# A change to a kernel

A Trainium2 kernel in raw Bass. Each change is traced through the code before it is run; then its result is given, and at the end why.

## The inputs

From the reference program:

~~~python
kernel_name = 'mk_macaron_d1_jaxref_r8_b66e17'
~~~

The reference program's inputs, by name, type and shape:

~~~text
L0_attn_x: float32 [4, 512, 128]
L0_attn_ln1_g: float32 [128]
L0_attn_ln1_b: float32 [128]
L0_attn_wq: float32 [128, 128]
L0_attn_wk: float32 [128, 128]
L0_attn_wv: float32 [128, 128]
L0_attn_wo: float32 [128, 128]
L0_attn_ln2_g: float32 [128]
L0_attn_ln2_b: float32 [128]
L0_attn_w1: float32 [128, 512]
L0_attn_w2: float32 [512, 128]
L0_ffn_router_W: float32 [128, 8]
L0_ffn_router_b: float32 [8]
L0_ffn_W1: float32 [8, 128, 512]
L0_ffn_b1: float32 [8, 512]
L0_ffn_W2: float32 [8, 512, 128]
L0_ffn_b2: float32 [8, 128]
~~~

## The kernel

This version passes the check below. Parts that the changes do not touch are left out, as marked.

~~~python
import numpy as np
import concourse.bass as bass
from concourse import mybir
from contextlib import ExitStack
P = 128
D = 128
B = 4
S = 512
TOK = B * S
T = TOK // P
GT = S // P
NG = T // GT
NE = 8
# ... lines 14 to 19 left out
NT = (TOK + NE * (P - 1)) // P
NV = NG * NE
TPE = TOK // P
TPE_BITS = TPE.bit_length() - 1
# ... lines 24 to 26 left out
PARTS = 2
NV1 = PARTS * NE
SURE = (TOK - S - NE * (P - 1) + P - 1) // P
CODES = NE * TPE + 1
ALIGNED = 32
MEAN_AT, RSTD_AT, TOK_AT, LG_AT = D, D + 1, D + 2, D + 4
PW = LG_AT + NE
# ... lines 34 to 36 left out
FIRST = 3
# ... lines 38 to 40 left out
DEEP = 4
# ... lines 42 to 48 left out
EPS = 1e-5
MAGIC = 1.5 * 2.0 ** 23
# ... lines 51 to 54 left out
def macaron_kernel(nc, x_d, g1_d, b1_d, wq_d, wk_d, wv_d, wo_d, g2_d, b2_d, w1_d, w2_d,
                   rw_d, rb_d, ew1_d, eb1_d, ew2_d, eb2_d, out_d):
    f32, bf16, f16 = mybir.dt.float32, mybir.dt.bfloat16, mybir.dt.float16
    i16, i32, u32 = mybir.dt.int16, mybir.dt.int32, mybir.dt.uint32
# ... lines 59 to 69 left out
    with ctx:
        def sb(name, shape, dt=f32):
            return ctx.enter_context(nc.sbuf_tensor(name, shape, dt))
# ... lines 73 to 82 left out
        avar = sb("avar", [P, T, 2])
        alog = sb("alog", [P, T, 2])
        aguess = sb("aguess", [P, T, 2])
        astep = sb("astep", [P, GT, 2])
# ... lines 87 to 100 left out
        ones_bf = sb("ones_bf", [P, P], bf16)
        before = sb("before", [P, P], bf16)
# ... lines 103 to 106 left out
        tileid = sb("tileid", [P, NT])
        token1 = sb("token1", [P, T])
        mhalf = sb("mhalf", [P, GT, 2])
        sel_end = sb("sel_end", [NV, NG, NE])
# ... lines 111 to 114 left out
        whole1 = sb("whole1", [1, NV1])
        ecapb = sb("ecapb", [P, GT, NE], bf16)
        ones_v = sb("ones_v", [NV, P])
# ... lines 118 to 123 left out
        oh = sb("oh", [P, T, NE], bf16)
        psum_e = sb("psum_e", [P, T])
        gate = sb("gate", [P, T])
        eid = sb("eid", [P, NT], i32)
        codei = sb("codei", [P, NT], i32)
# ... lines 129 to 133 left out
        hits = sb("hits", [P, 1])
        sums = sb("sums", [P, NG, NE])
# ... lines 136 to 145 left out
        ewc_own = sb("ewc_own", [P, UNROLL, CW])
        xT = sb("xT", [D, RING, P])
        hT = sb("hT", [P, RING, F])
        ysb = sb("ysb", [P, NT, D])
        Yg = xnT
        pay = sb("pay", [P, T, PW])
        ohsum = sb("ohsum", [P, NE], bf16)
        posu1 = sb("posu1", [P, T], u32)
# ... lines 154 to 159 stand in the diff
        h1 = sb("h1", [P, 2, GT, D])
        h1T = sb("h1T", [D, 2, S])
        eqrq = sb("eqrq", [D, 2, 2, S])
        eq, rq = eqrq[:, 0, :, :], eqrq[:, 1, :, :]
        Xp = eqrq[:, :, :, :].rearrange("p a b s -> p (a b s)")[:, 0:UNROLL * PW].rearrange("p (u w) -> p u w", w=PW)
        phiq = sb("phiq", [D, 2, S])
        ek = sb("ek", [P, 2, GT, D])
# ... lines 167 to 177 left out
        bank = [ctx.enter_context(nc.psum_tensor(f"bank{i}", [P, 512], f32)) for i in range(8)]
# ... lines 179 to 188 left out
        dve_chain = sem("dve_chain")
# ... lines 190 to 194 left out
        rstd_ready = sem("rstd_ready")
# ... lines 196 to 209 left out
        hits_ps = sem("hits_ps")
        hits_ready = sem("hits_ready")
        counts_ps = sem("counts_ps")
        tcol_ready = sem("tcol_ready")
        steps_ps = sem("steps_ps")
        inv_ready = sem("inv_ready")
        code_ps = sem("code_ps")
# ... lines 217 to 237 left out
        a_var = sem("a_var")
        a_log = sem("a_log")
        a_guess = sem("a_guess")
# ... lines 241 to 271 left out
        w2_ps = sem("w2_ps")
        x3_ready = sem("x3_ready")
# ... lines 274 to 281 left out
        list_ready = sem("list_ready")
        codes_ready = sem("codes_ready")
# ... lines 284 to 293 left out
        LN = [(kind, b) for kind in ("m0", "l", "m1") for b in range(B)]
        LN_AT = {k: i + 1 for i, k in enumerate(LN)}
# ... lines 296 to 301 left out
        def load_list(eng, table, most):
            return nc.values_load_multi_w_load_instructions(
                table, [eng.engine], min_val=0, max_val=most,
                skip_runtime_bounds_check_because="the engine that makes the table clamps all of it to this range")[1]
# ... lines 306 to 324 left out
        def ups_before_down(m, k):
            first = k + 2 if m == 0 and k > DEEP else k + 1
# ... lines 327 to 331 left out
        def row_bank(b, j):
            if b + 2 < B:
                return bank[6 + b % 2]
            return bank[((6, 7, 2, 4), (7, 6, 1, 3))[b - (B - 2)][j]]
# ... lines 336 to 339 left out
        def _(sp):
            for g in range(NG):
                sp.dma_start(x[:, g * GT:(g + 1) * GT, :], x_v[:, g, :, :]).then_inc(x_in[g], 16)
            sp.dma_start(rb[:, :], rb_d.unsqueeze(0).broadcast_to([P, NE])).then_inc(rb_in, 16)
            sp.dma_start(eb1r[:, :], eb1_d.rearrange("e (c p) -> (e c) p", p=P)).then_inc(eb_in, 16)
            sp.dma_start(ew[:, :, B2_AT:W2_AT], eb2_d.unsqueeze(0).broadcast_to([P, NE, D])).then_inc(ew_in, 16)
            sp.dma_start(ew[:, :, W1_AT:W1_AT + F], ew1_d.rearrange("e p f -> p e f")).then_inc(ew_in, 16)
            load_w2(sp, range(NE - W2_BY_ACT))
# ... lines 348 to 351 left out
            def load_weights(t, e):
                sp.dma_start(ewc[t.ahead], ew[:, bass.ds(e, 1), 0:CW].squeeze(1)).then_inc(ewc_in[t.ahead], 16)
            def store_slots(k):
                sp.dma_start(slot_scr_v[:, k, :], ysb[:, k, :]).then_inc(y_stored[group_of(k)], 16)
            sp.wait_ge(whole_ready, 1)
            codes = load_list(sp, codei[0:1, 0:NT], NE * TPE - 1)
            sp.wait_ge(ew_in, 16 * 2)
            sp.wait_ge(ebias_ready, 1)
            for k in range(NT):
                t = Tile(k)
                if k == 1:
                    sp.wait_ge(g_in[0], 16)
                if k >= FIRST:
                    sp.wait_ge(xg_T, max(1, k - LEAD))
                if k >= UNROLL:
                    sp.wait_ge(y_ready, 1 + k - UNROLL)
                    store_slots(k - UNROLL)
                load_weights(t, expert_of(codes[k]))
            for n, k in enumerate(range(NT - UNROLL, NT)):
                sp.wait_ge(y_ready, 1 + k)
                store_slots(k)
                for out, src in attention_weights[2 * n:2 * n + 2]:
                    sp.dma_start(out, src).then_inc(w_in if n < 4 else ffw_in, 16)
            sp.wait_ge(fill_ready, FILL_PARTS)
            sp.wait_ge(yb_in[NG - 1], 16 * GT)
            for at in range(0, FILL, T * D):
# ... lines 378 to 388 stand in the diff
                if k == FIRST + 1:
                    for g in range(NG):
                        sp.wait_ge(scattered[g], 16 * GT)
                    for n in range(SURE, UNROLL):
                        load_rows(sp, Tile(n), codes[n])
                if k >= UNROLL:
                    sp.wait_ge(out_done[t.ahead], 16 * t.round)
                    load_rows(sp, t, codes[k])
                    sp.wait_ge(o_ready, 1 + k - UNROLL)
                sp.wait_ge(xg_T, NT + max(1, k - LEAD))
                load_weights(t, expert_of(codes[k]))
            for u in range(UNROLL):
                sp.wait_ge(out_done[u], 16 * uses(u))
        @block.gpsimd
        def _(pool):
            chain = [0]
            def link(ins):
                chain[0] += 1
                ins.then_inc(pool_chain, 1)
                pool.wait_ge(pool_chain, chain[0])
            g = nc.gpsimd
            g.memset(ident[:, :], 0.0).then_inc(pool_chain, 1)
            g.memset(ones_bf[:, :], 1.0).then_inc(pool_chain, 1)
# ... lines 412 to 415 left out
            g.memset(sel_end[:, :, :], 1.0).then_inc(pool_chain, 1)
# ... lines 417 to 419 left out
            g.memset(add_step[:, 1:2], float(TPE)).then_inc(pool_chain, 1)
            g.memset(ones_v[:, :], 1.0).then_inc(pool_chain, 1)
            g.memset(whole[:, :], (P - 1.0) / P - 0.498046875).then_inc(pool_chain, 1)
            g.memset(whole1[:, NE:NV1], -0.498046875).then_inc(pool_chain, 1)
            g.memset(whole1[:, 0:NE], (P - 1.0) / P - 0.498046875).then_inc(pool_chain, 1)
# ... lines 425 to 451 left out
            def first_rstd(n):
# ... lines 453 to 455 left out
                g.tensor_tensor(out=rstd[:, ts, 0:1], in0=vin[:, n % 2, :, 0:1], in1=mhalf[:, :, 0:1], op=ALU.pow
                                ).then_inc(rstd_ready, 1)
            def normaliser(at):
                kind, n = LN[at]
                pool.wait_ge(stats_ready, at + 1)
                a, ts = at % 2, slice(n * GT, (n + 1) * GT)
                v = pay[:, ts, RSTD_AT:RSTD_AT + 1] if kind == "m1" else mv[:, ts, 1:2]
                g.tensor_scalar(vin[:, a, :, 0:1], v, 1.0, EPS, ALU.mult, ALU.add).then_inc(pool_chain, 1)
                chain[0] += 1
                if kind == "m1":
                    pool.wait_ge(pool_chain, chain[0])
                    g.tensor_tensor(out=v, in0=vin[:, a, :, 0:1], in1=mhalf[:, :, 0:1], op=ALU.pow).then_inc(rstd_ready, 1)
                    return
                if kind == "l":
                    g.tensor_scalar(nmean[:, a, :, :], mv[:, ts, 0:1], -1.0, None, ALU.mult).then_inc(pool_chain, 1)
                    chain[0] += 1
                    pool.wait_ge(pool_chain, chain[0])
                    link(g.tensor_tensor(out=rstd[:, ts, 0:1], in0=vin[:, a, :, 0:1], in1=mhalf[:, :, 0:1], op=ALU.pow))
                    g.tensor_tensor(out=shift[:, ts, 0:1], in0=rstd[:, ts, 0:1], in1=nmean[:, a, :, :],
                                    op=ALU.mult).then_inc(rstd_ready, 1)
                    return
                pool.wait_ge(pool_chain, chain[0])
                g.tensor_tensor(out=rstd[:, ts, 0:1], in0=vin[:, a, :, 0:1], in1=mhalf[:, :, 0:1], op=ALU.pow
                                ).then_inc(rstd_ready, 1)
# ... lines 480 to 509 left out
            g.memset(pay[:, :, TOK_AT + 1:LG_AT], 0.0).then_inc(pay_ready, 1)
# ... lines 511 to 552 left out
            def second_rows(b):
                pool.wait_ge(rstd_ready, LN_AT["l", b])
# ... lines 555 to 558 left out
                for t in range(b * GT, (b + 1) * GT):
                    last = g.tensor_scalar(h1[:, b % 2, t % GT, :], xi[:, t, :], rstd[:, t, 0:1], shift[:, t, 0:1],
                                           ALU.mult, ALU.add)
                last.then_inc(h2_by_pool, 1)
            def residuals(b):
# ... lines 564 to 567 left out
                g.tensor_tensor(out=xi[:, b * GT:(b + 1) * GT, :], in0=xi[:, b * GT:(b + 1) * GT, :],
                                in1=x[:, b * GT:(b + 1) * GT, :], op=ALU.add).then_inc(res_ready, 1)
            def scatter_rows(b, part=range(GT)):
                pool.wait_ge(pos_ready, b + 1)
                for j in part:
                    t = b * GT + j
                    g.indirect_dma_start(out=row_scr, out_offset=bass.IndirectOffsetOnAxis(ap=posu1[:, t:t + 1], axis=0),
                                         in_=pay[:, t, :], in_offset=None).then_inc(scattered[b], 16)
# ... lines 576 to 584 left out
            for b in range(B):
# ... lines 586 to 588 left out
            g.tensor_scalar(gb[:, 2:4], gb[:, 2:4], 10.0, None, ALU.mult).then_inc(gb_ready, 1)
            first_rows(2)
            g.tensor_scalar(ew[:, :, B1_AT:W2_AT], ew[:, :, B1_AT:W2_AT], 0.5, None, ALU.mult).then_inc(b2_halved, 1)
            first_rows(3)
            normaliser(LN_AT["l", 0] - 1)
            second_rows(0)
            normaliser(LN_AT["l", 1] - 1)
            residuals(0)
            normaliser(LN_AT["l", 2] - 1)
            second_rows(2)
            residuals(1)
            normaliser(LN_AT["l", 3] - 1)
            residuals(2)
# ... lines 602 to 613 stand in the diff
            A = nc.scalar.activation
            def take_xn(m, g):
                act.wait_ge(xnT_ps, m * NG + g + 1)
                A(xnT[:, g * GT:(g + 1) * GT, :], bank[xn_bank(m, g)][:, :], ACT.Copy).then_inc(xnT_ready, 1)
            def take_last_xn():
                for n, bk in enumerate((0, 4)):
                    act.wait_ge(xnT_ps, 2 * NG + n)
                    A(xnT[:, T - GT + 2 * n:T - GT + 2 * n + 2, :], bank[bk][:, 2 * n * P:(2 * n + 2) * P], ACT.Copy
                      ).then_inc(xnT_ready, 1)
            def exponentials():
                act.wait_ge(lg_ready, picks(0))
                A(ex[:, :, :], lg[:, :, :], ACT.Exp).then_inc(ex_ready, 1)
            def chances(k):
                t = Tile(k)
                act.wait_ge(xp_in[t.ahead], 16 * (1 + t.round))
                A(ex1[:, t.ahead, :], Xp[:, t.ahead, LG_AT:PW], ACT.Exp).then_inc(ex1_ready, 1)
            def experts(m):
                for k in range(NT):
# ... lines 632 to 634 left out
                    for c in range(FC):
                        if k + 1 == NT and c % 2 == 0:
                            act.wait_ge(last_ps, m * FC // 2 + 1 + c // 2)
                        last = A(hT[:, t.slot, c * P:(c + 1) * P], up_bank(k, c)[:, c * P:(c + 1) * P],
                                 ACT.Relu, scale=0.5 if m else 1.0, bias=ewc[t.ahead][:, B1_AT + c:B1_AT + c + 1])
# ... lines 640 to 646 left out
            def normal1(b, part=range(GT)):
                act.wait_ge(a_ready, b + 1)
                for j in part:
                    t = b * GT + j
                    last = A(h1[:, b % 2, j, :], x[:, t, :], ACT.Identity, scale=rstd[:, t, 1:2], bias=shift[:, t, 1:2])
                if part[-1] == (GT // 2 if b == 0 else GT) - 1:
                    last.then_inc(h1_ready, 1)
            def guess_rstd(b):
                ts = slice(b * GT, (b + 1) * GT)
                act.wait_ge(a_var, 2 * (b + 1))
# ... lines 657 to 662 stand in the diff
                    last = A(xn[:, t, :], x[:, t, :], ACT.Identity, scale=rstd[:, t, 0:1], bias=shift[:, t, 0:1])
                last.then_inc(xn_ready, 1)
            def store_xn(g):
                if g == POOL_ROWS:
                    act.wait_ge(xn_by_pool, 1)
                else:
                    act.wait_ge(xn_ready, 1 + g - (g > POOL_ROWS))
                act.dma_start(xn_scr_v[:, g, :, :], xn[:, g * GT:(g + 1) * GT, :]).then_inc(xn_stored[g], 16)
            def row_hits():
                act.wait_ge(const_ready, 12)
                act.wait_ge(rf_ready, 1)
                for n, t in enumerate(range(T - ROWS_BY_ACT, T)):
                    last = A(off_row[:, n, :], rowid[:, :], ACT.Abs, scale=-1.0, bias=rf[:, t:t + 1])
                last.then_inc(off_ready, 1)
                act.wait_ge(off_ready, 1)
                for n, t in enumerate(range(T - ROWS_BY_ACT, T)):
                    A(inr[:, t, :], off_row[:, n, :], ACT.Relu, scale=minus_token1[:, t:t + 1], bias=token1[:, t:t + 1]
                      ).then_inc(inr_by_act, 1)
            act.dma_start(rw[:, :], rw_d).then_inc(rw_in, 16)
            nc.scalar.preload_act_table_set("natural_log_exp_and_others")
# ... lines 683 to 697 left out
            def norm1(b):
                act.wait_ge(h1T_ps, b + 1)
                A(h1T[:, b % 2, :], bank[0][:, :], ACT.Identity, scale=gb[:, 0:1], bias=gb[:, 1:2]
                  ).then_inc(h1T_ready, 1)
            def attention_input(b):
                act.wait_ge(a_ready, b + 1)
                for t in range(b * GT, (b + 1) * GT):
                    last = A(xi[:, t, :], x[:, t, :], ACT.Identity, scale=rstd[:, t, 0:1], bias=shift[:, t, 0:1])
                last.then_inc(xi_ready, 1)
            def take_kv(b):
# ... lines 708 to 710 left out
                A(rk[:, s, :, :], bank[3][:, :].rearrange("p (t d) -> p t d", d=D), ACT.Relu).then_inc(k_out, 1)
                act.wait_ge(v_ps, b + 1)
                A(vx[:, s, :, 0:D], bank[4][:, :].rearrange("p (t d) -> p t d", d=D), ACT.Copy).then_inc(v_out, 1)
            def take_q(b, attention=None):
# ... lines 715 to 719 left out
                A(rq[:, s, :], bank[2][:, :], ACT.Relu).then_inc(q_out, 1)
            def normal2(b):
                act.wait_ge(rstd_ready, LN_AT["l", b])
# ... lines 723 to 731 left out
            def lookup(b, chunks=range(FC)):
                for c in chunks:
                    act.wait_ge(level_ready, b * FC + c + 1)
                    A(actT[:, b % 2, c, :], level[:, c, :], ACT.Gelu_apprx_tanh, scale=0.1).then_inc(act_ready, 1)
            def take_att(b):
                act.wait_ge(attT_ps, b + 1)
                A(attT[:, b % 2, :], bank[1][:, :], ACT.Copy).then_inc(attT_ready, 1)
# ... lines 739 to 764 left out
            normal2(3)
            lookup(1, range(2))
            norm2(2)
            lookup(1, range(2, FC))
            norm2(3)
            lookup(2, range(2))
            take_xn(1, 0)
            lookup(2, range(2, FC))
# ... lines 773 to 783 stand in the diff
                load_rows(act, Tile(k), codes[k])
            experts(1)
        @block.tensor
        def _(pe):
            mm = nc.tensor.matmul
            def keep_warm(n):
                for _ in range(n):
                    mm(bank[2][:, :], ones_bf[:, :], bc(ones_bf[:, :].unsqueeze(1), [P, 4, P]), start=True, stop=True)
            pe.wait_ge(const_ready, 2)
            keep_warm(5)
            def turn_xn(m, g):
                if m == 0:
                    pe.wait_ge(x_in[g], 16)
                else:
                    pe.wait_ge(h2T_ready, B)
                if g >= 2 - m:
                    pe.wait_ge(xnT_ready, m * NG + g - 1 + m)
                for j in range(GT):
# ... lines 802 to 804 left out
                    last = nc.tensor.transpose(bank[xn_bank(m, g)][:, j * P:(j + 1) * P],
                                               pay[:, t, 0:D] if m else x[:, t, :], ident[:, :])
                last.then_inc(xnT_ps, 1)
            def turn_last(j):
                pe.wait_ge(x3_ready, x3_count(B - 1, j))
                if j == 0:
                    pe.wait_ge(xnT_ready, 2 * NG - 1)
                turned = nc.tensor.transpose(bank[0 if j < 2 else 4][:, j * P:(j + 1) * P],
                                             pay[:, T - GT + j, 0:D], ident[:, :])
                if j % 2 == 1:
                    turned.then_inc(xnT_ps, 1)
            def logits_last(n):
                pe.wait_ge(xnT_ready, 2 * NG + n)
                if n == 0:
                    pe.wait_ge(pos_ready, NG - 1)
                for j in range(2 * n, 2 * n + 2):
                    last = mm(bank[5][:, j * NE:(j + 1) * NE], xnT[:, T - GT + j, :], rwc[:, :], start=True, stop=True)
                if n == 1:
                    last.then_inc(logits_ps, 1)
            def logits(m, g):
# ... lines 825 to 829 left out
                for j in range(GT):
                    last = mm(bank[logits_bank(m, g)][:, (at + j) * NE:(at + j + 1) * NE], xnT[:, g * GT + j, :], rwc[:, :], start=True, stop=True)
                last.then_inc(logits_ps, 1)
            def ranks():
# ... lines 834 to 836 left out
                mm(bank[5][0:NV, 0:1], whole[:, :], ones_v[0:1, 0:1], start=True, stop=False, skip_group_check=True)
                mm(bank[5][0:NV, 2:4], ident[0:NV, 0:NV], add_step[:, :], start=False, stop=False, skip_group_check=True)
                def spread(t):
                    return mm(R[:, (t + 1) * NE:T * NE], ones_bf[:, :], bc(oh[:, t, :].unsqueeze(1), [P, T - 1 - t, NE]),
                              start=False, stop=t == T - 2, skip_group_check=True)
                mm(R[:, 0:T * NE], ones_bf[0:1, :], bc(ecapb[0:1, 0, :].unsqueeze(1), [1, T, NE]),
                   start=True, stop=False, skip_group_check=True)
                mm(R[:, 0:PICKED * NE], before[:, :], oh[:, 0:PICKED, :], start=False, stop=False, skip_group_check=True)
                for t in range(PICKED):
                    spread(t)
                keep_warm(1)
                pe.wait_ge(oh_ready, picks(0))
                mm(bank[4][:, 4:5], oh[:, :, :].rearrange("p t e -> p (t e)"), ones_bf[:, 0:1], start=True, stop=True
                   ).then_inc(hits_ps, 1)
                mm(bank[6][:, 0:NT], ones_v[0:1, :], tileid[0:1, :], start=True, stop=False, skip_group_check=True)
                mm(R[:, PICKED * NE:T * NE], before[:, :], oh[:, PICKED:T, :], start=False, stop=False,
                   skip_group_check=True)
# ... lines 854 to 856 left out
                pe.wait_ge(hits_ready, 1)
                mm(bank[5][0:NV, 0:1], sums[:, :, :].rearrange("p g e -> p (g e)"), hits[:, :], start=False, stop=True,
                   skip_group_check=True).then_inc(counts_ps, 1)
# ... lines 860 to 862 left out
            def tile_list():
                pe.wait_ge(tcol_ready, 1)
                mm(bank[5][0:NV, 2:3], sel_end[:, :, :].rearrange("v g e -> v (g e)"), tcol[:, :],
                   start=False, stop=True, skip_group_check=True)
                mm(bank[5][0:NV, 3:4], sel_step[:, :, :].rearrange("v g e -> v (g e)"), tcol[:, :],
                   start=False, stop=True, skip_group_check=True).then_inc(steps_ps, 1)
                keep_warm(1)
                pe.wait_ge(inv_ready, 1)
                mm(bank[6][:, 0:NT], ones_v[0:NV - 1, :], inv[0:NV - 1, :], start=False, stop=True,
                   skip_group_check=True).then_inc(code_ps, 1)
            def ranks1(b):
                ts = slice(b * GT, (b + 1) * GT)
                R = bank[5][:, GT * NE:2 * GT * NE]
                if b == NG - 1:
                    mm(bank[4][0:NV1, 0:1], whole1[:, :], ones_v[0:1, 0:1], start=True, stop=False, skip_group_check=True)
                    mm(bank[4][0:NV1, 2:4], ident[0:NV1, 0:NV1], add_step[0:NV1, :], start=False, stop=False,
                       skip_group_check=True)
                    mm(bank[6][:, 0:NT], ones_v[0:1, :], tileid[0:1, :], start=True, stop=False, skip_group_check=True)
# ... lines 881 to 886 stand in the diff
                mm(R, ones_bf[0:1, :], ecapb[0:1, :, :], start=True, stop=False, skip_group_check=True)
                mm(R, before[:, :], oh[:, ts, :], start=False, stop=False, skip_group_check=True)
                if b >= 1:
                    pe.wait_ge(ohsum_ready, b)
                    mm(R, ones_bf[:, :], bc(ohsum[:, :].unsqueeze(1), [P, GT, NE]), start=False, stop=False,
                       skip_group_check=True)
                for j in range(GT - 1):
                    last = mm(R[:, (j + 1) * NE:GT * NE], ones_bf[:, :],
# ... lines 895 to 913 stand in the diff
                pe.wait_ge(inq_ready, 1)
                for t in range(T):
                    if t < T - ROWS_BY_ACT - ROWS_BY_POOL:
                        pe.wait_ge(inr_ready, t + 1)
                    elif t < T - ROWS_BY_ACT:
                        pe.wait_ge(inr_by_pool, t + 1 - (T - ROWS_BY_ACT - ROWS_BY_POOL))
                    else:
                        pe.wait_ge(inr_by_act, t + 1 - (T - ROWS_BY_ACT))
                    last = mm(bank[4][:, 0:NT], inr[:, t, :], inq[:, t, :], start=t == 0, stop=t == T - 1)
# ... lines 923 to 929 left out
            def experts(m, e):
# ... lines 931 to 937 left out
                def up(k):
# ... lines 939 to 941 left out
                    for c in range(FC):
                        last = mm(up_bank(k, c)[:, c * P:(c + 1) * P], ewc[t.ahead][:, c * P:(c + 1) * P],
# ... lines 944 to 973 left out
            mm(bank[4][:, 0:NE], avg[:, :], rw[:, :], start=True, stop=True).then_inc(rwmean_ps, 1)
# ... lines 975 to 1014 left out
            def queries(b):
                if b >= 1:
                    pe.wait_ge(q_out, b)
                mm(bank[2][:, :], wq[:, :], h1T[:, b % 2, :], start=True, stop=True).then_inc(q_ps, 1)
# ... lines 1019 to 1066 left out
            def down2(b):
                if b >= 2:
                    pe.wait_ge(x3_ready, x3_count(B - 2, GT - 1) if b + 1 == B else x3_count(b - 2, GT - 1))
                pe.wait_ge(act_ready, (b + 1) * FC)
                for j in range(GT):
                    if j == 1 and b >= 1:
                        logits(1, b - 1)
                    if j == GT - 1 and b >= 1:
                        ranks1(b - 1)
                        if b + 1 == B:
                            turn_last(0)
                            turn_last(1)
                    if b + 2 == B and j >= 2:
                        pe.wait_ge(level_ready, (B - 1) * FC + (1, 3)[j - 2])
                    for c in range(FC):
                        last = mm(row_bank(b, j)[:, j * P:(j + 1) * P], actT[:, b % 2, c, j * P:(j + 1) * P],
                                  w2[:, c, :], start=c == 0, stop=c == FC - 1)
                    if j + 1 == GT or b + 2 >= B:
                        last.then_inc(w2_ps, 1)
            for b in range(B):
# ... lines 1087 to 1091 left out
                else:
# ... lines 1093 to 1095 left out
                    if b + 1 < B:
# ... lines 1097 to 1101 left out
            turn_att(B - 1)
            turn2(1)
            project(B - 1)
            up2(0, range(3, FC))
            up2(1)
            turn2(2)
            down2(0)
            turn2(3)
            for b in range(1, B):
                if b + 1 < B:
# ... lines 1112 to 1130 stand in the diff
            chain = [0]
            v = nc.vector
            def link(ins):
                chain[0] += 1
                ins.then_inc(dve_chain, 1)
                dve.wait_ge(dve_chain, chain[0])
            def later(ins):
                chain[0] += 1
                ins.then_inc(dve_chain, 1)
                return chain[0]
            def statistics(kind, n, src, at=mv):
                for j in range(GT):
                    last = v.bn_stats(stat[:, j, :], src[:, n * GT + j, :])
                link(last)
# ... lines 1145 to 1147 left out
                dve.wait_ge(stats_ready, LN_AT[kind, n])
            def pick(m, g, n=1):
                ts, nt = slice(g * GT, (g + n) * GT), n * GT
                lg_at = pay[:, ts, LG_AT:PW] if m else lg[:, ts, :]
                scale = pay[:, ts, RSTD_AT:RSTD_AT + 1] if m else rstd[:, ts, 0:1]
                dve.wait_ge(logits_ps, m * NG + g + n)
                dve.wait_ge(rstd_ready, LN_AT[f"m{m}", g + n - 1])
                link(v.tensor_tensor(out=lg_at,
                                     in0=bank[logits_bank(m, g)][:, 0:nt * NE].rearrange("p (t e) -> p t e", e=NE),
                                     in1=bc(scale, [P, nt, NE]), op=ALU.mult))
                link(v.tensor_tensor(out=lg_at, in0=lg_at,
                                     in1=bc(rb[:, :].unsqueeze(1), [P, nt, NE]), op=ALU.add))
                link(v.tensor_reduce(lmax[:, ts], lg_at, AX, ALU.max))
                v.tensor_tensor(out=lg_at, in0=lg_at, in1=bc(lmax[:, ts].unsqueeze(2), [P, nt, NE]),
                                op=ALU.subtract).then_inc(lg_ready, 1)
# ... lines 1163 to 1165 left out
                link(v.scalar_tensor_tensor(out=key[:, ts, :], in0=lg_at, scalar=0.0,
                                            in1=bc(prefer[:, :].unsqueeze(1), [P, nt, NE]),
                                            op0=ALU.is_ge, op1=ALU.mult))
                link(v.tensor_reduce(kmax[:, ts], key[:, ts, :], AX, ALU.max))
                v.tensor_tensor(out=oh[:, ts, :], in0=key[:, ts, :], in1=bc(kmax[:, ts].unsqueeze(2), [P, nt, NE]),
# ... lines 1171 to 1176 left out
            def row_hits(tiles):
                for t in tiles:
                    v.tensor_scalar(inr[:, t, :], rowid[:, :], rf[:, t:t + 1], token1[:, t:t + 1],
                                    ALU.is_equal, ALU.mult).then_inc(inr_ready, 1)
            def first_shift(g):
                ts = slice(g * GT, (g + 1) * GT)
                dve.wait_ge(rstd_ready, g + 1)
                v.scalar_tensor_tensor(out=shift[:, ts, 0:1], in0=rstd[:, ts, 0:1], scalar=-1.0, in1=mv[:, ts, 0:1],
                                       op0=ALU.mult, op1=ALU.mult).then_inc(shift_ready, 1)
            def list_sources():
                dve.wait_ge(src_ps, 1)
                v.tensor_scalar(srcu[:, :], bank[4][:, 0:NT], 1.0, 0.0, ALU.subtract, ALU.max).then_inc(src_ready, 1)
            def route():
                dve.wait_ge(oh_ready, picks(0))
                dve.wait_ge(const_ready, 11)
                dve.wait_ge(hits_ps, 1)
                v.tensor_copy(hits[:, :], bank[4][:, 4:5]).then_inc(hits_ready, 1)
                dve.wait_ge(counts_ps, 1)
                v.tensor_scalar(tcol[:, :], bank[5][0:NV, 0:1], MAGIC, MAGIC, ALU.add, ALU.subtract).then_inc(tcol_ready, 1)
                dve.wait_ge(rank_ps, 1)
                R = bank[3]
                link(v.tensor_tensor(out=v3[:, :, :], in0=R[:, 0:T * NE].rearrange("p (t e) -> p t e", e=NE),
                                     in1=oh[:, :, :], op=ALU.mult))
                pos_done = later(v.tensor_reduce(pos[:, :], v3[:, :, :], AX, ALU.add))
                dve.wait_ge(steps_ps, 1)
                v.tensor_scalar(inv[:, :], tileid[0:NV, :], bank[5][0:NV, 2:3], bank[5][0:NV, 3:4], ALU.is_ge, ALU.mult
                                ).then_inc(inv_ready, 1)
                dve.wait_ge(dve_chain, pos_done)
                link(v.tensor_scalar(qf[:, :], pos[:, :], 1.0 / P, -0.498046875, ALU.mult, ALU.add))
                qf_done = later(v.tensor_scalar(qf[:, :], qf[:, :], MAGIC, MAGIC, ALU.add, ALU.subtract))
                dve.wait_ge(dve_chain, qf_done)
                v.scalar_tensor_tensor(out=rf[:, :], in0=qf[:, :], scalar=-float(P), in1=pos[:, :],
                                       op0=ALU.mult, op1=ALU.add).then_inc(rf_ready, 1)
                dve.wait_ge(rf_ready, 1)
                row_hits(range(2))
                dve.wait_ge(code_ps, 1)
                v.tensor_scalar(codei[:, :], bank[6][:, 0:NT], NE * TPE - 1.0, None, ALU.min).then_inc(whole_ready, 1)
                dve.wait_ge(whole_ready, 1)
                v.tensor_scalar(eid[:, :], codei[:, :], TPE_BITS, None, ALU.arith_shift_right).then_inc(eid_ready, 1)
# ... lines 1216 to 1219 left out
                link(v.tensor_tensor(out=kq[:, :, :], in0=inq[:, :, :], in1=bc(tileid[:, :].unsqueeze(1), [P, T, NT]),
                                     op=ALU.mult))
                link(v.tensor_reduce(ktok[:, :], kq[:, :, :], AX, ALU.add))
                v.scalar_tensor_tensor(out=posu[:, :], in0=ktok[:, :], scalar=float(P), in1=rf[:, :],
                                       op0=ALU.mult, op1=ALU.add).then_inc(posu_ready, 1)
                gates()
            def place(b):
                ts = slice(b * GT, (b + 1) * GT)
                R = bank[5][:, GT * NE:2 * GT * NE].rearrange("p (t e) -> p t e", e=NE)
                dve.wait_ge(rank1_ps, b + 1)
                link(v.tensor_tensor(out=v3[:, ts, :], in0=R, in1=oh[:, ts, :], op=ALU.mult))
                with nc.allow_low_precision(reason="a sum of one whole number below 2 to the 14 and zeros"):
                    v.tensor_reduce(posu1[:, ts], v3[:, ts, :], AX, ALU.add).then_inc(pos_ready, 1)
                if b + 1 < NG:
                    with nc.allow_low_precision(reason="sums of up to 16 ones"):
# ... lines 1235 to 1251 stand in the diff
                    t = Tile(k)
                    dve.wait_ge(xg_T, m * NT + 1 + t.k)
                    v.tensor_copy(xT[:, t.slot, :], bank[t.parity][:, 0:P]).then_inc(xT_ready, 1)
                def take_y(k):
                    t = Tile(k)
                    dve.wait_ge(y_ps, m * NT + 1 + t.k)
                    if m == 0:
                        v.tensor_tensor(out=ysb[:, t.k, :], in0=bank[4 + t.parity][:, 0:D],
                                        in1=ewc[t.ahead][:, B2_AT:W2_AT], op=ALU.add).then_inc(y_ready, 1)
                    else:
                        dve.wait_ge(dve_chain, rest_done[k])
                        v.scalar_tensor_tensor(out=ysb[:, k, :], in0=bank[4 + t.parity][:, 0:D],
                                               scalar=gate1[:, k:k + 1], in1=ysb[:, k, :], op0=ALU.mult, op1=ALU.add
                                               ).then_inc(o_ready, 1)
                def normal(k):
# ... lines 1267 to 1270 left out
                    v.tensor_scalar(Xg[:, t.ahead, :], Xp[:, t.ahead, 0:D], Xp[:, t.ahead, MEAN_AT:MEAN_AT + 1],
                                    Xp[:, t.ahead, RSTD_AT:RSTD_AT + 1], ALU.subtract, ALU.mult).then_inc(xg_ready, 1)
                rest_done = {}
                def rest_of_rows(k):
                    t = Tile(k)
                    dve.wait_ge(ex1_ready, k + 1)
                    link(v.tensor_reduce(sum1[:, k:k + 1], ex1[:, t.ahead, :], AX, ALU.add))
                    link(v.reciprocal(gate1[:, k:k + 1], sum1[:, k:k + 1]))
                    rest_done[k] = later(v.scalar_tensor_tensor(
                        out=ysb[:, k, :], in0=ewc[t.ahead][:, B2_AT:W2_AT], scalar=gate1[:, k:k + 1],
                        in1=Xp[:, t.ahead, 0:D], op0=ALU.mult, op1=ALU.add))
# ... lines 1282 to 1315 left out
            def first_variances(b):
# ... lines 1317 to 1320 left out
                v.tensor_scalar(avar[:, ts, 0:1], mv[:, ts, 1:2], 1.0, EPS, ALU.mult, ALU.add).then_inc(a_var, 1)
                v.tensor_scalar(avar[:, ts, 1:2], mv[:, ts, 1:2], 1.0 + EPS, EPS * EPS, ALU.mult, ALU.add).then_inc(a_var, 1)
# ... lines 1323 to 1327 left out
            def finish_rstd(b):
                ts = slice(b * GT, (b + 1) * GT)
                dve.wait_ge(a_guess, b + 1)
# ... lines 1331 to 1335 left out
                v.scalar_tensor_tensor(out=shift[:, ts, :], in0=rstd[:, ts, :], scalar=-1.0,
                                       in1=bc(mv[:, ts, 0:1], [P, GT, 2]), op0=ALU.mult, op1=ALU.mult).then_inc(a_ready, 1)
# ... lines 1338 to 1356 left out
            v.tensor_scalar(sums[:, :, :], sums[:, :, :], 1.0 / P, None, ALU.mult).then_inc(sums_ready, 1)
# ... lines 1358 to 1360 left out
            v.tensor_tensor(out=rwc[:, :], in0=rw[:, :], in1=bank[4][:, 0:NE], op=ALU.subtract).then_inc(rwc_ready, 1)
# ... lines 1362 to 1375 left out
            def phi(dst, e, r, done):
                v.scalar_tensor_tensor(out=dst, in0=e, scalar=1.0, in1=r, op0=ALU.min, op1=ALU.add).then_inc(done, 1)
# ... lines 1378 to 1466 left out
            for b in range(B - 2):
# ... lines 1468 to 1473 left out
                v.tensor_tensor(out=pay[:, b * GT:(b + 1) * GT, 0:D],
                                in0=bank[6 + b % 2][:, :].rearrange("p (t d) -> p t d", d=D),
                                in1=xi[:, b * GT:(b + 1) * GT, :], op=ALU.add).then_inc(x3_ready, 1)
                dve.wait_ge(x3_ready, b + 1)
                statistics("m1", b, pay[:, :, 0:D], pay[:, :, MEAN_AT:RSTD_AT + 1])
            def row_tile(b, j):
                t = b * GT + j
                dve.wait_ge(w2_ps, x3_count(b, j))
                v.tensor_tensor(out=pay[:, t, 0:D], in0=row_bank(b, j)[:, j * P:(j + 1) * P], in1=xi[:, t, :], op=ALU.add
                                ).then_inc(x3_ready, 1)
                dve.wait_ge(x3_ready, x3_count(b, j))
                return later(v.bn_stats(stat[:, j, :], pay[:, t, 0:D]))
            def row_statistics(b, stats_done):
                dve.wait_ge(dve_chain, stats_done)
                for j in range(GT):
                    last = v.bn_aggr(pay[:, b * GT + j, MEAN_AT:RSTD_AT + 1], stat[:, j, :])
                last.then_inc(stats_ready, 1)
                dve.wait_ge(stats_ready, LN_AT["m1", b])
            quantise(B - 1)
            dve.wait_ge(res_ready, B - 1)
            row_tile(B - 2, 0)
            pick(1, NG - 3)
            row_tile(B - 2, 1)
# ... lines 1497 to 1509 stand in the diff
            list_tiles()
            experts(1)
_INS = ['L0_attn_x', 'L0_attn_ln1_g', 'L0_attn_ln1_b', 'L0_attn_wq', 'L0_attn_wk', 'L0_attn_wv', 'L0_attn_wo',
        'L0_attn_ln2_g', 'L0_attn_ln2_b', 'L0_attn_w1', 'L0_attn_w2', 'L0_ffn_router_W', 'L0_ffn_router_b',
        'L0_ffn_W1', 'L0_ffn_b1', 'L0_ffn_W2', 'L0_ffn_b2']
_OUTS = [((B, S, D), 'float32')]
def kernel(**inputs):
# ... lines 1517 to 1533 left out
~~~

## The check

Each version is built for the chip and then run in the instruction-level simulator with its race detector on. The run must end, and the outputs must be finite and agree with the reference within bounds. A version can fail by a data race, a semaphore race, a deadlock, NaN or inf, wrong values, a read of memory that it has not written, or a refusal by the build. The simulator fills memory that was never written with NaN and refuses most reads of bytes that still belong to an earlier tile.

## Change 1, to the kernel above

~~~diff
--- before.py
+++ after.py
@@ -154,6 +154,11 @@
         tcol1 = sb("tcol1", [NV1, 1])
         inv1 = sb("inv1", [NV1, NT])
         lists = sb("lists", [P, 2, ALIGNED], i32)
+        first_lists = sb("first_lists", [NE, 2, ALIGNED], i32)
+        hits_a = sb("hits_a", [P, 1])
+        tcol_a = sb("tcol_a", [NE, 1])
+        step_a = sb("step_a", [NE, 1])
+        inv_a = sb("inv_a", [NE, SURE])
         ex1 = sb("ex1", [P, UNROLL, NE])
         sum1 = sb("sum1", [P, NT])
         gate1 = sb("gate1", [P, NT])
@@ -378,11 +383,11 @@
                 n = min(T * D, FILL - at)
                 sp.dma_start(row_fill_v[:, at:at + n], xn[:, :, :].rearrange("p t d -> p (t d)")[:, 0:n]).then_inc(fill_done, 16)
             sp.wait_ge(list_ready, 1)
-            first = load_list(sp, lists[0:1, 1, 0:FIRST], NE - 1)
+            first = load_list(sp, first_lists[0:1, 1, 0:FIRST], NE - 1)
             sp.wait_ge(b2_halved, 1)
             for k in range(FIRST):
                 load_weights(Tile(k), first[k])
-            sp.wait_ge(codes_ready, 1)
+            sp.wait_ge(codes_ready, 2)
             codes = load_list(sp, lists[0:1, 0, 0:NT], CODES - 1)
             for k in range(FIRST, NT):
                 t = Tile(k)
@@ -602,12 +607,11 @@
             normaliser(LN_AT["m1", 0] - 1)
             residuals(B - 1)
             pool.wait_ge(fill_done, 16 * len(range(0, FILL, T * D)))
+            scatter_rows(0, range(GT // 2))
+            normaliser(LN_AT["m1", 1] - 1)
+            scatter_rows(0, range(GT // 2, GT))
             for b in range(1, B):
-                ahead_of = GT // 2 if b + 1 < B else 1
-                scatter_rows(b - 1, range(ahead_of))
-                normaliser(LN_AT["m1", b] - 1)
-                scatter_rows(b - 1, range(ahead_of, GT))
-            scatter_rows(B - 1)
+                scatter_rows(b)
             store_rows()
         @block.scalar
         def _(act):
@@ -657,6 +661,12 @@
                 A(alog[:, ts, :], avar[:, ts, :], ACT.Ln).then_inc(a_log, 1)
                 act.wait_ge(a_log, b + 1)
                 A(aguess[:, ts, :], alog[:, ts, :], ACT.Exp, scale=-0.5).then_inc(a_guess, 1)
+            def guess_last(b):
+                ts = slice(b * GT, (b + 1) * GT)
+                act.wait_ge(a_var, 2 * B + 1 + b - (B - 2))
+                A(alog[:, ts, 0:1], avar[:, ts, 0:1], ACT.Ln).then_inc(a_log, 1)
+                act.wait_ge(a_log, B + 1 + b - (B - 2))
+                A(aguess[:, ts, 0:1], alog[:, ts, 0:1], ACT.Exp, scale=-0.5).then_inc(a_guess, 1)
             def renormalise(g):
                 act.wait_ge(shift_ready, g + 1)
                 for t in range(g * GT, (g + 1) * GT):
@@ -773,11 +783,13 @@
             lookup(3, range(2))
             take_xn(1, 1)
             lookup(3, range(2, FC))
+            nc.scalar.preload_act_table_set("natural_log_exp_and_others")
             take_xn(1, 2)
+            guess_last(B - 2)
             take_last_xn()
-            nc.scalar.preload_act_table(ACT.Exp)
+            guess_last(B - 1)
             act.wait_ge(codes_ready, 1)
-            codes = load_list(act, lists[0:1, 0, 0:SURE], CODES - 1)
+            codes = load_list(act, first_lists[0:1, 0, 0:SURE], CODES - 1)
             for g in range(NG - 1):
                 act.wait_ge(scattered[g], 16 * GT)
             for k in range(SURE):
@@ -881,6 +893,9 @@
                 pe.wait_ge(oh_ready, picks(1, b))
                 if b == 0:
                     pe.wait_ge(pay_ready, 2)
+                if b == NG - 2:
+                    mm(bank[7][0:(b + 1) * GT * NE, 0:1], oh[:, 0:(b + 1) * GT, :].rearrange("p t e -> p (t e)"),
+                       ones_bf[:, 0:1], start=True, stop=True, skip_group_check=True).then_inc(hits_ps, 1)
                 if b == NG - 1:
                     mm(bank[6][:, NT:NT + 1], oh[:, :, :].rearrange("p t e -> p (t e)"), ones_bf[:, 0:1],
                        start=False, stop=True, skip_group_check=True).then_inc(hits_ps, 1)
@@ -895,19 +910,35 @@
                               bc(oh[:, b * GT + j, :].unsqueeze(1), [P, GT - 1 - j, NE]),
                               start=False, stop=j == GT - 2, skip_group_check=True)
                 last.then_inc(rank1_ps, 1)
+            def first_counts():
+                rows = (NG - 1) * GT * NE
+                pe.wait_ge(hits_ready, 2)
+                mm(bank[7][0:NE, 2:3], whole1[:, NE:NV1], ones_v[0:1, 0:1], start=False, stop=False, skip_group_check=True)
+                mm(bank[7][0:NE, 8:8 + SURE], ones_v[0:1, 0:NE], tileid[0:1, 0:SURE], start=False, stop=False,
+                   skip_group_check=True)
+                mm(bank[7][0:NE, 2:3], sums[0:rows, 1, :], hits_a[0:rows, :], start=False, stop=True, skip_group_check=True
+                   ).then_inc(counts_ps, 1)
+            def first_ends():
+                pe.wait_ge(tcol_ready, 2)
+                mm(bank[7][0:NE, 4:5], sel_end[0:NE, NG - 1, :], tcol_a[:, :], start=False, stop=True, skip_group_check=True
+                   ).then_inc(steps_ps, 1)
+            def first_codes():
+                pe.wait_ge(inv_ready, 2)
+                mm(bank[7][0:NE, 8:8 + SURE], ones_v[0:NE, 0:NE], inv_a[:, :], start=False, stop=True, skip_group_check=True
+                   ).then_inc(code_ps, 1)
             def tile_list1():
                 first = NG - PARTS
-                pe.wait_ge(hits_ready, 2)
+                pe.wait_ge(hits_ready, 3)
                 mm(bank[4][0:NV1, 0:1], sums[:, 0:PARTS, :].rearrange("p g e -> p (g e)"), hits[:, :],
                    start=False, stop=True, skip_group_check=True).then_inc(counts_ps, 1)
                 keep_warm(2)
-                pe.wait_ge(tcol_ready, 2)
+                pe.wait_ge(tcol_ready, 3)
                 mm(bank[4][0:NV1, 2:3], sel_end[0:NV1, first:NG, :].rearrange("v g e -> v (g e)"), tcol1[:, :],
                    start=False, stop=True, skip_group_check=True)
                 mm(bank[4][0:NV1, 3:4], sel_step[0:NV1, first:NG, :].rearrange("v g e -> v (g e)"), tcol1[:, :],
                    start=False, stop=True, skip_group_check=True).then_inc(steps_ps, 1)
                 keep_warm(2)
-                pe.wait_ge(inv_ready, 2)
+                pe.wait_ge(inv_ready, 3)
                 mm(bank[6][:, 0:NT], ones_v[0:NV1 - 1, :], inv1[0:NV1 - 1, :], start=False, stop=True,
                    skip_group_check=True).then_inc(code_ps, 1)
             def sources():
@@ -1112,19 +1143,23 @@
                     up2(b + 1)
                 turn_xn(1, b - 1)
                 down2(b)
+            first_counts()
             turn_last(2)
             logits_last(0)
-            keep_warm(1)
+            first_ends()
             turn_last(3)
+            keep_warm(3)
+            first_codes()
+            logits_last(1)
+            keep_warm(2)
+            pe.wait_ge(list_ready, 1)
+            e = load_list(pe, first_lists[0:1, 1, 0:SURE], NE - 1)
             keep_warm(4)
-            logits_last(1)
-            keep_warm(8)
             ranks1(NG - 1)
             tile_list1()
-            keep_warm(10)
-            pe.wait_ge(list_ready, 1)
-            e = load_list(pe, lists[0:1, 1, 0:NT], NE - 1)
-            keep_warm(9)
+            keep_warm(3)
+            pe.wait_ge(list_ready, 2)
+            e = e + load_list(pe, lists[0:1, 1, 0:NT - SURE], NE - 1)
             experts(1, e)
         @block.vector
         def _(dve):
@@ -1235,17 +1270,51 @@
                         v.tensor_reduce(ohsum[:, :], oh[:, 0:(b + 1) * GT, :].rearrange("p t e -> p e t"), AX, ALU.add
                                         ).then_inc(ohsum_ready, 1)
             def take_hits():
+                dve.wait_ge(hits_ps, 3)
+                v.tensor_copy(hits[:, :], bank[6][:, NT:NT + 1]).then_inc(hits_ready, 1)
+            def first_hits():
+                rows = (NG - 1) * GT * NE
                 dve.wait_ge(hits_ps, 2)
-                v.tensor_copy(hits[:, :], bank[6][:, NT:NT + 1]).then_inc(hits_ready, 1)
+                v.tensor_copy(hits_a[0:rows, :], bank[7][0:rows, 0:1]).then_inc(hits_ready, 1)
+            def first_tiles():
+                dve.wait_ge(counts_ps, 2)
+                v.tensor_scalar(tcol_a[:, :], bank[7][0:NE, 2:3], MAGIC, MAGIC, ALU.add, ALU.subtract).then_inc(tcol_ready, 1)
+                dve.wait_ge(tcol_ready, 2)
+                return later(v.tensor_scalar(step_a[:, :], tcol_a[:, :], -1.0, float(TPE), ALU.mult, ALU.add))
+            def first_steps(step_done):
+                dve.wait_ge(dve_chain, step_done)
+                dve.wait_ge(steps_ps, 2)
+                v.tensor_scalar(inv_a[:, :], tileid[0:NE, 0:SURE], bank[7][0:NE, 4:5], step_a[:, 0:1], ALU.is_ge, ALU.mult
+                                ).then_inc(inv_ready, 1)
+            def first_list():
+                dve.wait_ge(code_ps, 2)
+                v.tensor_scalar(first_lists[0:NE, 0, 0:SURE], bank[7][0:NE, 8:8 + SURE], NE * TPE - 1.0, None, ALU.min
+                                ).then_inc(codes_ready, 1)
+                dve.wait_ge(codes_ready, 1)
+                v.tensor_scalar(first_lists[0:NE, 1, 0:SURE], first_lists[0:NE, 0, 0:SURE], TPE_BITS, None, ALU.arith_shift_right
+                                ).then_inc(list_ready, 1)
+            def variances(b):
+                ts = slice(b * GT, (b + 1) * GT)
+                v.tensor_scalar(avar[:, ts, 0:1], pay[:, ts, RSTD_AT:RSTD_AT + 1], 1.0, EPS, ALU.mult, ALU.add
+                                ).then_inc(a_var, 1)
+            def deviations(b):
+                ts = slice(b * GT, (b + 1) * GT)
+                dve.wait_ge(a_guess, B + 1 + b - (B - 2))
+                link(v.scalar_tensor_tensor(out=astep[:, :, 0:1], in0=aguess[:, ts, 0:1], scalar=-0.5, in1=aguess[:, ts, 0:1],
+                                            op0=ALU.mult, op1=ALU.mult))
+                link(v.tensor_tensor(out=astep[:, :, 0:1], in0=astep[:, :, 0:1], in1=avar[:, ts, 0:1], op=ALU.mult))
+                v.scalar_tensor_tensor(out=pay[:, ts, RSTD_AT:RSTD_AT + 1], in0=astep[:, :, 0:1], scalar=1.5,
+                                       in1=aguess[:, ts, 0:1], op0=ALU.add, op1=ALU.mult).then_inc(rstd_ready, 1)
             def list_tiles():
-                dve.wait_ge(counts_ps, 2)
+                dve.wait_ge(counts_ps, 3)
                 v.tensor_scalar(tcol1[:, :], bank[4][0:NV1, 0:1], MAGIC, MAGIC, ALU.add, ALU.subtract).then_inc(tcol_ready, 1)
-                dve.wait_ge(steps_ps, 2)
+                dve.wait_ge(steps_ps, 3)
                 v.tensor_scalar(inv1[:, :], tileid[0:NV1, :], bank[4][0:NV1, 2:3], bank[4][0:NV1, 3:4], ALU.is_ge, ALU.mult
                                 ).then_inc(inv_ready, 1)
-                dve.wait_ge(code_ps, 2)
+                dve.wait_ge(code_ps, 3)
                 link(v.tensor_scalar(codei[:, :], bank[6][:, 0:NT], NE * TPE - 1.0, None, ALU.min))
-                v.tensor_scalar(lists[:, 1, 0:NT], codei[:, :], TPE_BITS, None, ALU.arith_shift_right).then_inc(list_ready, 1)
+                v.tensor_scalar(lists[:, 1, 0:NT - SURE], codei[:, SURE:NT], TPE_BITS, None, ALU.arith_shift_right
+                                ).then_inc(list_ready, 1)
                 v.tensor_scalar(lists[:, 0, 0:NT], bank[6][:, 0:NT], CODES - 1.0, None, ALU.min).then_inc(codes_ready, 1)
             def experts(m):
                 def take_x(k):
@@ -1497,13 +1566,21 @@
             row_tile(B - 2, 2)
             place(NG - 3)
             row_statistics(B - 2, row_tile(B - 2, 3))
+            variances(B - 2)
             dve.wait_ge(res_ready, B)
             row_tile(B - 1, 0)
+            deviations(B - 2)
             pick(1, NG - 2)
             row_tile(B - 1, 1)
+            first_hits()
             place(NG - 2)
             row_tile(B - 1, 2)
+            step_done = first_tiles()
             row_statistics(B - 1, row_tile(B - 1, 3))
+            variances(B - 1)
+            first_steps(step_done)
+            first_list()
+            deviations(B - 1)
             pick(1, NG - 1)
             take_hits()
             place(NG - 1)
~~~

### Trace

1. Hunks in order.
 - Buffers: `first_lists` [8,2,32] i32, `hits_a`, `tcol_a`, `step_a`, `inv_a` [8,5].
 - SP: `first` now comes from `first_lists`; codes wait for `codes_ready` 2.
 - Pool: `normaliser` for m1 groups 2 and 3 is gone; scatters run whole per group.
 - ACT: `guess_last` on `a_var`, `a_log`, `a_guess`; the table preload moves ahead of `take_xn(1, 2)`; ACT codes come from `first_lists`.
 - PE: an early hits matmul in `bank[7]`; `first_counts`, `first_ends`, `first_codes`; `tile_list1` thresholds become 3; two list loads.
 - DVE: `first_hits`, `first_tiles`, `first_steps`, `first_list`, `variances`, `deviations`; `list_tiles` thresholds become 3 and its expert list is shifted by SURE.

2. Constants: T=16, GT=4, NG=4, NE=8, NT=3064//128=23, NV1=16. SURE=(2048-512-1016+127)//128=5. The first three groups have 1536 tokens, so at least 520 lie in full tiles, that is 5 full tiles. `hits_a` uses rows=3*4*8=96, which matches `oh[:, 0:12, :]`, M=96.

3. Does the partial list equal the head of the full list? `whole1[:, NE:NV1]` is -0.498, so columns 8..15 (part 1) round down, while part 0 rounds up. Part 1 is thus the full-tile count over the earlier groups, and `sums[0:rows, 1, :]` is the same part. At 127/128-0.498=0.494 rounding gives 0, a floor. Ends need a triangle v<=e. The code then is k + sum over passed experts of (16 - count), and `step_a` = -tcol+16 gives exactly that. The fill of `sel_end`, `sums` and `add_step` is left out. The full program orders part 0 rows against output NG-1, the last output row being excluded by `inv1[0:NV1 - 1]`, which agrees with `sel_end[0:NE, NG - 1]` being the triangle. Expert 7's end is at least 5, so k<=4 never passes it.

4. Does the hits matmul clobber `bank[7]`? `row_bank(3,0)` is bank 7, columns 0:128, written in `down2(3)` before `ranks1(2)` at j=3. `ranks1(2)` waits `oh_ready` for pick(1,2), and DVE runs `row_tile(B - 1, 0)` with its `x3_ready` wait before that pick. The read is over. `row_bank(2,1)` in bank 7 was read earlier still.

5. Written bits: `start=True` with M=96 clears the bits of bank 7 in quadrants 0..2, as the Trainium skill's PSUM page states. Column 2 is then overwritten by the floor term and added to by the counts; column 4 is overwritten once; columns 8:13 get tileid, then add the inv sum. No other printed start lands in bank 7 between: `keep_warm` uses bank 2, `turn_last` 0 and 4, `logits_last` 5. `up_bank` for experts is left out, but experts come after `list_ready` 2, later than `first_list`'s read.

6. Bank collisions on 7: `first_hits` reads after hits_ps 2, and PE returns after hits_ready 2. `first_tiles` reads after counts_ps 2, PE returns after tcol_ready 2. `first_steps` reads after steps_ps 2, PE returns after inv_ready 2. `first_list` reads after code_ps 2. Each handover is strict, so neither overlap nor RAW is open. `keep_warm` in bank 2: row (2,2) was read before `row_tile(3,0)`.

7. Counts: hits_ps 1 (ranks), 2 (ranks1(2)), 3 (ranks1(3)); `take_hits` waits 3. hits_ready, counts_ps, tcol_ready, steps_ps, inv_ready and code_ps each rise 1,2,3. list_ready 1 and codes_ready 1 come from `first_list`, 2 from `list_tiles`. a_var stood at 2*4=8, then 9 and 10; a_guess and a_log at 4, then 5 and 6. The waits 2*B+1 and B+1 match if the first pass ran for all four groups; `normal1` and `attention_input` wait a_ready b+1, which needs it.

8. `rstd_ready` now has two writers. Could DVE's increment stand in for Pool's tenth? m1 values are 9..12. `pick(1, NG - 3)` on DVE waits 10 before `deviations(B - 2)` adds 11. So Pool is finished, and `deviations(B - 1)` makes 12. The only printed late waiters are the picks.

9. Deadlock, walked through. PE: turn_xn(1,2), down2(3) j=0, logits(1,2), j=1, j=2, ranks1(2). ranks1(2) needs pick(1,2), which needs deviations(2), needing a_guess 5. ACT does take_xn(1,2), whose transposes are already issued, then guess_last(2), needing a_var 9 from `variances(B - 2)` before `row_tile(3,0)`. Closed. turn_last(1) needs row (3,1), after pick(1,2); met. Then j=3 is issued, and `first_counts` needs hits_ready 2, given after ranks1(2). DVE `place(2)` has rank1_ps 3, row (3,2) follows, and `first_tiles` needs counts_ps 2; met.

10. Tail: turn_last(2) needs row (3,2), done before `first_tiles`. logits_last(0) needs xnT_ready 8 and pos_ready 3, met. first_ends issues; turn_last(3) needs row (3,3), which DVE does after first_tiles. DVE: variances(3), first_steps (steps_ps 2 available), first_list needs first_codes, which needs inv_ready 2. ACT takes xnT_ps 9, then guess_last(3) with a_var 10, and DVE's deviations(3) gets a_guess 6. logits_last(1), pick(1,3), ranks1(3) and tile_list1 follow. No cycle.

11. Data ordering of the new root. `variances` reads the variance after the `stats_ready` wait. ACT waits a_var, then its own a_log before Exp. `deviations` forms (1.5 - 0.5*v*g*g)*g with links between its dependent ops, and the final write is waited on in pick. The row scatter of groups 2 and 3 waits pos_ready 3 and 4, both after those picks. Old `aguess` reads were before a_ready. `step_a` is guarded by `dve_chain`.

12. Tables: all `lookup` Gelu calls precede the preload; Ln and Exp both lie in `natural_log_exp_and_others`, as the ScalarE page says, and Copy and Relu are fillers. Later Exp in `chances` is in it too.

13. Earlier buffer reuse: SP's first weight loads and ACT's Xp loads now start before pick(1,3). `list_ready` 1 follows row (3,3), hence the end of FFN matmuls and of attention; Xp's alias eqrq is dead. Any alias of `ewc` is left out (lines 167-177). ACT still waits scattered[0..2].

14. List contents: PE takes 5 from `first_lists` and 18 from `lists[0:1, 1, 0:18]`, written from `codei[:, 5:23]`: total 23, same order. SP indexes `first[k]` for 3, then full codes from `lists[..0..]`, which still holds all 23. Experts are clamped to 127>>4=7, within bounds.

15. Legality: DVE ops start at partition 0 and take one PSUM tensor or a pointer scalar; PSUM outputs are only PE's; fp32 pairs with fp32, bf16 with bf16. The new SBUF tensors add up to about 300 bytes.

16. Forecast: no fault is found on the printed lines. The riskiest access is the hits matmul into bank 7 over row (3,0), closed by `pe.wait_ge(oh_ready, picks(1, b))` behind `row_tile(B - 1, 0)`. What remains is left-out aliasing and the fill of the selection tables.

Verdict before the run: it passes the check (chance of passing: 84 in 100).

### Result

The version passed the check.

## Why change 1 passed

A near version failed with a data race:

~~~text
PsumBankConflict: PSUM bank conflict (core 0): PE WRITE(bank7) and the earlier DVE READ(bank7) both use PSUM bank 7, partitions 0-31, and nothing orders them: the earlier instruction is DVE instruction #348 and engine PE is only synchronized with DVE instructions through #341.
Prior Instruction I-5087 : DVE TensorTensor wait:S[w2_ps]>=7 out=[dt.float32@pay_set+1680:[[2240, 128], [1, 128]]] in=[dt.float32@bank7_set:[[512, 128], [1, 128]], dt.float32@xi_set+1536:[[2048, 128], [1, 128]]] op=AluOpType.add  update:S[x3_ready]++1
[cut]
~~~

From that version to this one (the hunks that bear on the fault; 3 others are left out):

~~~diff
--- before.py
+++ after.py
@@ -886,7 +886,4 @@
                 ts = slice(b * GT, (b + 1) * GT)
                 R = bank[5][:, GT * NE:2 * GT * NE]
-                if b == NG - 2:
-                    mm(bank[7][:, 8:8 + SURE], ones_v[0:1, :], tileid[0:1, 0:SURE], start=True, stop=False, skip_group_check=True)
-                    mm(bank[7][0:NE, 2:3], whole1[:, NE:NV1], ones_v[0:1, 0:1], start=False, stop=False, skip_group_check=True)
                 if b == NG - 1:
                     mm(bank[4][0:NV1, 0:1], whole1[:, :], ones_v[0:1, 0:1], start=True, stop=False, skip_group_check=True)
@@ -899,5 +896,5 @@
                 if b == NG - 2:
                     mm(bank[7][0:(b + 1) * GT * NE, 0:1], oh[:, 0:(b + 1) * GT, :].rearrange("p t e -> p (t e)"),
-                       ones_bf[:, 0:1], start=False, stop=True, skip_group_check=True).then_inc(hits_ps, 1)
+                       ones_bf[:, 0:1], start=True, stop=True, skip_group_check=True).then_inc(hits_ps, 1)
                 if b == NG - 1:
                     mm(bank[6][:, NT:NT + 1], oh[:, :, :].rearrange("p t e -> p (t e)"), ones_bf[:, 0:1],
@@ -917,4 +914,7 @@
                 rows = (NG - 1) * GT * NE
                 pe.wait_ge(hits_ready, 2)
+                mm(bank[7][0:NE, 2:3], whole1[:, NE:NV1], ones_v[0:1, 0:1], start=False, stop=False, skip_group_check=True)
+                mm(bank[7][0:NE, 8:8 + SURE], ones_v[0:1, 0:NE], tileid[0:1, 0:SURE], start=False, stop=False,
+                   skip_group_check=True)
                 mm(bank[7][0:NE, 2:3], sums[0:rows, 1, :], hits_a[0:rows, :], start=False, stop=True, skip_group_check=True
                    ).then_inc(counts_ps, 1)
~~~

The passing version holds because PE's first reuse of bank 7 comes late enough. `row_bank(3, 0)` is bank 7, and `row_tile(B - 1, 0)` reads it. DVE then waits for its own `x3_ready` and only afterwards runs `pick(1, NG - 2)`, which yields the `oh` that PE awaits. In `ranks1(2)` the first bank 7 matmul stands behind `pe.wait_ge(oh_ready, picks(1, b))`. With `start=True` it clears the bits of the three quadrants that it writes, so `first_counts` may use `start=False` after `hits_ready` 2.

The near version put two bank 7 matmuls (`tileid`, `whole1`) above that wait. Its message names the DVE read: `w2_ps`>=7, output at 1680 = 12 * 140 and xi at 1536 = 12 * 128, hence t = 12, row (3, 0). PE was synchronised with DVE only through #341, short of #348. The PE write is likely the `tileid` matmul, the first into the bank; the message does not name it.

The deciding rule, two engines on one bank and quadrant need an order, comes from the message and from the Trainium skill's PSUM page. That page says such an overlap on trn2 raises an error and can return wrong data. Neither version is shown run on a chip: not run.

The trace in hindsight. The forecast was right. Steps 4 and 5 decided it: step 4 checked the new bank 7 write against the very DVE read that the near version's message names, and step 5 the bit clearing that the hits matmul, which now carries `start=True`, does. One remark in step 1 is false: scatters do not all run whole per group, since group 0 is still scattered in two halves around `normaliser(LN_AT["m1", 1] - 1)`; only groups 1 to 3 run whole. The forecast does not rest on it. Recounted: NT 23, SURE 5, the 96 rows, `rstd_ready` 10 to 12, `a_var` 9 and 10, and 288 bytes of new SBUF tensors against "about 300". Step 3 rested on the left-out fill of `sel_end` and `sums`, step 7 on the first pass running for all four groups, steps 5 and 13 on left-out `up_bank` and `ewc` lines, and step 4 on the left-out `picks`. The pass settles these doubts for the simulator only.

To carry over. When a change makes TensorE write early into a PSUM bank that VectorE has been reading, find the last read of that bank and check that TensorE's first new write, set-up matmuls included, stands behind a wait that read precedes.
